# A change to a kernel

A Trainium2 kernel in raw Bass for eight cores. Each change is traced through the code before it is run; then its result is given, and at the end why.

## The inputs

From the reference program:

~~~python
kernel_name = 'mk_vit_tower_d1_tok_img512_r4_0fbce1'
~~~

The reference program's inputs, by name, type and shape, before any split over the cores:

~~~text
x: float32 [16, 128, 60, 108]
L0_tok_W: float32 [128, 6272]
L0_tok_b: float32 [128]
L0_attn_qkv_w: float32 [384, 128]
L0_attn_qkv_b: float32 [384]
L0_attn_out_w: float32 [128, 128]
L0_attn_out_b: float32 [128]
L0_ffn_ln1_g: float32 [128]
L0_ffn_ln1_b: float32 [128]
L0_ffn_Wq: float32 [128, 128]
L0_ffn_bq: float32 [128]
L0_ffn_Wk: float32 [128, 128]
L0_ffn_bk: float32 [128]
L0_ffn_Wv: float32 [128, 128]
L0_ffn_bv: float32 [128]
L0_ffn_Wo: float32 [128, 128]
L0_ffn_bo: float32 [128]
L0_ffn_gate_W: float32 [128, 8]
L0_ffn_gate_b: float32 [8]
L0_ffn_W1: float32 [8, 128, 512]
L0_ffn_b1: float32 [8, 512]
L0_ffn_W2: float32 [8, 512, 128]
L0_ffn_b2: float32 [8, 128]
~~~

## The kernel

This version passes the check below. Parts that the changes do not touch are left out, as marked.

~~~python
from contextlib import ExitStack
import numpy as np
import concourse.bass as bass
from concourse import mybir
F32 = mybir.dt.float32
F32R = mybir.dt.float32r
BF16 = mybir.dt.bfloat16
I32 = mybir.dt.int32
ALU = mybir.AluOpType
ACT = mybir.ActivationFunctionType
AX = mybir.AxisListType
CORES = 8
B_ALL, C, HI, WI = 16, 128, 60, 108
B = B_ALL // CORES
KH, STRIDE, PAD = 7, 3, 3
HO, WO = (HI + 2 * PAD - KH) // STRIDE + 1, (WI + 2 * PAD - KH) // STRIDE + 1
TAPS = KH * KH
L = HO * WO
HL = L // 2
H, HD = 8, C // 8
KB = 120
NB = L // KB
HB = NB // 2
GH = 4
NG = H // GH
# ... lines 26 to 35 stand in the diff
EPS = 1e-5
SCALE = 1.0 / float(HD) ** 0.5
SLOTS = KB
TILES = (L + E * (SLOTS - 1)) // SLOTS
GROUPS = ((0, 4), (4, 3), (7, 3), (10, 3))
assert GROUPS[-1][0] + GROUPS[-1][1] == TILES
GW = GROUPS[0][1] * SLOTS
# ... lines 43 to 47 left out
CHUNKS = (((0, 11), (11, 10), (21, 10)), ((27, 11), (38, 11), (49, 11)))
FIRST_ROW = (-PAD, STRIDE * HROWS - PAD)
CH = len(CHUNKS[0])
# ... lines 51 to 62 stand in the diff
MAX0_AT, MAX0_TAPS = 52, 38
ROWS_AFTER = 6
def unit(u):
    return u // NG % B, u // (NG * B), u % NG
# ... lines 67 to 92 stand in the diff
            step, _, hf = name.partition(".")
# ... lines 94 to 96 left out
        at = (u - 2 * n) * STEPS + s
        if -STEPS <= at < 4 * STEPS:
            yield i, l, at
def unit_stacked(u):
    return ((1, 0), (0, 1), (1, 1))[u // 2]
def chain_no(i, l):
    return l * B + i
# ... lines 104 to 118 left out
DVE_AT = (
# ... lines 120 to 125 left out
    {"add.0": (-3, 1), "centre.0": (-1, 1), "add.1": (2, 1), "centre.1": (3, 0), "split.0": (5, 1),
     "split.1": (6, 0), "choose": (8, 1), "place": (9, 1), "assign": (10, 0), "into.0": (10, 1),
# ... lines 128 to 137 stand in the diff
     "moved.2": (19, 1), "moved.3": (20, 1)},
    {"inverse.0": (-1, 1), "tokens.0": (2, 0), "inverse.1": (4, 1), "tokens.1": (5, 1), "exp": (8, 1),
     "moved.0": (11, 0), "load.0": (11, 1), "slots.0": (11, 1), "slots.1": (12, 0), "load.1": (12, 1),
     "load.2": (14, 1), "load.3": (14, 1), "moved.1": (15, 1), "moved.2": (19, 1), "moved.3": (22, 0),
# ... lines 142 to 151 stand in the diff
PICK_AT = 8
# ... lines 153 to 160 left out
def beside(table, u, s, place):
    for i, l, at in chains(u, s):
        for name, where in table[l + (l == ATT and i == B - 1)].items():
            if where == (at, place):
# ... lines 165 to 185 stand in the diff
        for half in range(2):
            use(f"conv{i}.{half}", "CV")
    for t in range(2 * TAPS):
        for step, n in first_chain(t):
# ... lines 190 to 199 stand in the diff
                use(name)
    for u in range(UNITS):
        for qh in range(2):
# ... lines 203 to 205 left out
    for u in range(UNITS + 4):
        for s in range(STEPS):
            for place in range(2):
                for step, n, i, l in beside(PE_AT, u, s, place):
# ... lines 210 to 216 stand in the diff
    return table
USES = slot_uses()
def slot(name):
    return USES[name][0]
def filled(name):
# ... lines 222 to 229 stand in the diff
    "q1": [C, C], "k1": [C, C], "v1": [C, C], "bv1": [KB, C], "o0": [C, NG, C], "o1": [C, NG, C],
    "gate_w": [C, E], "gate_b": [KB, NB, E], "key": [KB, NB, E], "b1": [C, E * FB], "b2": [1, E * C],
    "ones": [C, C], "earlier": [KB, KB], "steps": [KB, E, NB], "first": [KB, E, E], "last": [1, E, E],
# ... lines 233 to 239 stand in the diff
    with ExitStack() as ctx:
        def sb(name, shape, dt=F32):
            return ctx.enter_context(nc.sbuf_tensor(name, shape, dt))
        def psum(name, shape):
            return ctx.enter_context(nc.psum_tensor(name, shape, F32))
        def sem(name):
            return ctx.enter_context(nc.semaphore(name))
        def halves(ap):
# ... lines 248 to 268 stand in the diff
        expert = [sb(f"expert{i}", [1, TILES], I32) for i in range(B)]
# ... lines 270 to 277 stand in the diff
        row_parts = sb("row_parts", [KB, 2, NB, C], F32R)
        with ExitStack() as early:
            def sb_conv(name, shape, dt=F32):
                return early.enter_context(nc.sbuf_tensor(name, shape, dt, side="right"))
# ... lines 282 to 284 left out
            x_parts = sb_conv("x_parts", [C, 2, 2, XSIZE], F32R)
# ... lines 286 to 298 stand in the diff
        P = [halves(t[0:KB, :]) for t in P_all]
        w2_tile = [t[:, 0:FF].rearrange("p (f n) -> p f n", f=FB) for t in P_all[0:2]]
# ... lines 301 to 310 left out
        def raw_and_parts(m, hf, c):
            row0, rows = CHUNKS[hf][c]
# ... lines 313 to 327 stand in the diff
        w_high, w_split = sem("w_high"), sem("w_split")
        consts_loaded, late_loaded, cleared = sem("consts_loaded"), sem("late_loaded"), sem("cleared")
        raw_in = [sem(f"raw_in{n}") for n in range(len(raw_buffers))]
        x_high, x_split = sem("x_high"), sem("x_split")
        full = {s: sem(f"{s}_full") for s in BANKS}
# ... lines 333 to 342 stand in the diff
        gate_step, gate_exp = sem("gate_step"), sem("gate_exp")
        rows_high, rows_split = sem("rows_high"), sem("rows_split")
        w1_picked, w2_picked = sem("w1_picked"), sem("w2_picked")
        into_ready, back_ready, moved_back = sem("into_ready"), sem("back_ready"), sem("moved_back")
        out_high, out_split = sem("out_high"), sem("out_split")
        weighted_out, y_ready, stored = sem("weighted_out"), sem("y_ready"), sem("stored")
# ... lines 349 to 367 stand in the diff
            def load_rows(m, hf, c):
                row0, rows = CHUNKS[hf][c]
                n = (m * 2 + hf) * CH + c
                if n > 2:
                    sp.wait_ge(x_split, n - 1)
# ... lines 373 to 379 left out
            def load_late(experts):
                for e in experts:
                    sp.dma_start(w1[:, e, :], consts["w1"][:, e, :]).then_inc(late_loaded, 16)
                    sp.dma_start(w2[:, FB * e:FB * (e + 1), :], consts["w2"][:, FB * e:FB * (e + 1), :]).then_inc(late_loaded, 16)
# ... lines 384 to 389 left out
            for name in LOADS:
                sp.dma_start(K[name][:], consts[name]).then_inc(consts_loaded, 16)
            for m, hf in ((0, 1), (1, 0), (1, 1)):
# ... lines 393 to 401 stand in the diff
                sp.dma_start(out[i], y[i][:]).then_inc(stored, 16)
            sp.wait_ge(stored, B * 16)
        @block.tensor
        def _(pe):
            def mm(out_ap, lhsT, rhs, start=True, stop=True, **kw):
                return nc.tensor.matmul(out_ap, lhsT, rhs, start=start, stop=stop, skip_group_check=True, **kw)
            def free(use):
                pe.wait_ge(read[slot(use)], before(use))
# ... lines 410 to 451 left out
            def out_half(l, i, hf):
# ... lines 453 to 457 left out
                for g in range(NG):
                    last = mm(half(use), K[f"o{a}"][:, g, :], on[g][:, cols(hf)], start=(g == 0), stop=(g == NG - 1))
# ... lines 460 to 509 stand in the diff
                pe.wait_ge(tok_ready, i * 2 + hf + 1)
                free(use)
# ... lines 512 to 560 left out
            def down(i, t):
# ... lines 562 to 570 left out
                last.then_inc(full[slot(use)], 1)
            def bring_back(i, t):
                n = i * TILES + t
                pe.wait_ge(out_split, n + 1)
# ... lines 575 to 581 stand in the diff
                                  start=(t == 0 and part == 0), stop=(t == TILES - 1 and part == 1))
                last.then_inc(moved_back, 1)
            pe.wait_ge(cleared, CLEARED)
# ... lines 585 to 588 left out
            for t in range(2 * TAPS):
                conv_tap(1, t // TAPS, t % TAPS)
                for step, hf in first_chain(t):
# ... lines 592 to 595 left out
                    else:
# ... lines 597 to 606 stand in the diff
                        out_half(l, i, n)
                    elif step == "mean":
# ... lines 609 to 619 left out
                    elif step in ("slots", "weights"):
# ... lines 621 to 648 stand in the diff
                        stage(*tile_at(g - lag))
# ... lines 650 to 652 left out
        def _(act):
# ... lines 654 to 667 left out
            def evacuate(i, name, hf):
# ... lines 669 to 671 left out
                nc.scalar.activation(qk[:, z, cols(hf)], half(use), ACT.Identity, bias=vec(f"{name}1")).then_inc(read[slot(use)], 1)
            def high(i, a, hf):
                c = chain_no(i, a)
                if a == 0:
                    act.wait_ge(rope_ready, (2 * i + hf + 1) * 2)
# ... lines 677 to 703 stand in the diff
                k = u * 2 + qh
# ... lines 705 to 707 left out
                nc.scalar.activation(sums[:], sums[:], ACT.Exp, scale=-1.0).then_inc(inverse_ready, 1)
# ... lines 709 to 749 left out
            nc.scalar.activation(minus[:], K["ident"][0:KB, 0:KB], ACT.Copy, scale=-1.0).then_inc(minus_ready, 1)
            evac_conv(0, 0)
            evac_conv(0, 1)
            for hf in range(2):
# ... lines 754 to 767 stand in the diff
                for t in group_tiles(g):
                    picked[i, t] = nc.scalar.value_load(expert[i][:, t:t + 1], min_val=0, max_val=E - 1)
            def chain_steps(u, s, place):
                for step, n, i, l in beside(ACT_AT, u, s, place):
                    if step == "inverse":
                        inverse_deviation(l, i, n)
                    elif step in PIECES:
# ... lines 775 to 782 stand in the diff
                        gate_exps(i)
# ... lines 784 to 789 left out
                    elif step == "load":
# ... lines 791 to 818 stand in the diff
                    hidden(*tile_at(g))
# ... lines 820 to 824 left out
        def _(dve):
# ... lines 826 to 853 left out
            def turn(i, name, hf):
# ... lines 855 to 866 left out
                if turned:
                    for part in (name[0], name):
                        use = f"{part}0.{i}.{hf}"
                        dve.wait_ge(read[slot(use)], filled(use))
                    nc.vector.tensor_tensor(qk[:, z, cols(hf)], xc[:, cols(hf)], sq[:, cols(hf)], ALU.add).then_inc(rope_ready, 1)
# ... lines 872 to 878 stand in the diff
                                        K[f"bv{l}"][:, :].rearrange("p (h d) -> p h d", d=HD).unsqueeze(1).to_broadcast([KB, HB, H, HD]),
# ... lines 880 to 897 stand in the diff
                hold(dve)
                nc.vector.stream_shuffle(sums[:], o_sb[:], [HD + r % HD for r in range(32)]).then_inc(sums_ready, 1)
# ... lines 900 to 952 left out
                nc.vector.tensor_tensor(share, tiles.unsqueeze(1).to_broadcast([KB, E, E]), K["first"][:], ALU.mult).then_inc(gate_step, 1)
# ... lines 954 to 968 left out
                nc.vector.tensor_tensor(share[0:1], tiles[0:1].unsqueeze(1).to_broadcast([1, E, E]), K["last"][:], ALU.mult).then_inc(gate_step, 1)
# ... lines 970 to 988 left out
            def into_slots(i, g):
# ... lines 990 to 992 left out
                    dve.wait_ge(full["CV"], filled(use))
# ... lines 994 to 1001 stand in the diff
                if t == 0:
                    dve.wait_ge(read["CV"], filled(f"slots.1.{i}"))
                if n >= 3:
                    dve.wait_ge(moved_back, n - 2)
                nc.vector.tensor_scalar(back[n % 3][:], slot_line[i], K["slot_no"][:, t:t + 1], None, ALU.is_equal).then_inc(back_ready, 1)
# ... lines 1007 to 1049 left out
            def chain_steps(u, s, place):
                for step, n, i, l in beside(DVE_AT, u, s, place):
# ... lines 1052 to 1069 left out
                    elif step == "diagonal":
# ... lines 1071 to 1088 stand in the diff
                if tile_at(g):
# ... lines 1090 to 1098 left out
        def _(pool):
            for hf in range(2):
                for part in range(2):
                    t = x_part(hf, part).bitcast(F32)
                    pad, inner = ((slice(0, PAD), slice(PAD, XROWS)), (slice(XROWS - 1, XROWS), slice(0, XROWS - 1)))[hf]
                    nc.gpsimd.memset(t[:, pad, :, :], 0.0).then_inc(cleared, 1)
# ... lines 1105 to 1145 stand in the diff
                if p >= 0:
                    pool.wait_ge(full["CV"], filled(f"out{p // B + 1}.{p % B}.{qh}"))
                hold(pool)
                nc.gpsimd.tensor_tensor(on[u % NG][:, cols(qh)], o_sb[:], sums[:], ALU.mult).then_inc(on_ready, 1)
# ... lines 1150 to 1153 left out
            ones(0)
# ... lines 1155 to 1164 stand in the diff
            def chain_steps(u, s):
                for where in range(2):
# ... lines 1167 to 1174 stand in the diff
                n = i * TILES + t
# ... lines 1176 to 1179 left out
                if n >= 2:
                    use = f"up{(n - 2) // TILES}.{(n - 2) % TILES}"
                    pool.wait_ge(full[slot(use)], filled(use))
                    hold(pool)
# ... lines 1184 to 1191 stand in the diff
                    if s == NB + 2:
# ... lines 1193 to 1207 left out
def layouts(p):
# ... lines 1209 to 1218 left out
    def rows(v):
        return np.broadcast_to(v, (KB, C))
    def const(shape, values):
        return np.broadcast_to(np.asarray(values, np.float32), shape)
# ... lines 1223 to 1228 left out
    consts = {
# ... lines 1230 to 1240 left out
        "ones": const((C, C), 1.0), "earlier": np.triu(np.ones((KB, KB), np.float32), 1),
# ... lines 1242 to 1248 stand in the diff
def kernel(**inputs):
# ... lines 1250 to 1263 left out
~~~

## The check

Each version is built for the chip and then run in the instruction-level simulator with its race detector on. The run must end, and the outputs must be finite and agree with the reference within bounds. A version can fail by a data race, a semaphore race, a deadlock, NaN or inf, wrong values, a read of memory that it has not written, or a refusal by the build. The simulator fills memory that was never written with NaN and refuses most reads of bytes that still belong to an earlier tile.

## Change 1, to the kernel above

~~~diff
--- before.py
+++ after.py
@@ -26,10 +26,9 @@
 ATT = 2
 UNITS = ATT * B * NG
 STEPS = 2 * NB
-PAIRS = GH * NB
-MAXIMA = 2 * PAIRS
-HEAD_MAXIMA = 2 * NB
-RING = 6
+GP = GH // 2
+MAXIMA = GP * NB * 2
+RING = 3
 NP = 4
 E, FF = 8, 4 * C
 FB = FF // C
@@ -51,12 +50,14 @@
 RAW_ROWS = 11
 W_CHUNKS = ((0, 8), (8, 16), (16, 24), (24, 32), (32, 40), (40, TAPS))
 BIG_TAPS = 40
-TERMS = ((0, 0), (0, 1), (1, 0), (1, 1), (0, 2), (2, 0))
-FIRST_LOW = 4
+TERMS = ((0, 0), (0, 1), (1, 0))
 SROWS = HD * len(TERMS)
-MAXROW = C - 3
-STACK_IN = 16 * len(TERMS)
-PART_STEPS = 5
+MAX_PARTS = 2
+TROWS = C // 2
+KROWS = SROWS + MAX_PARTS
+STACK_IN = 2 * 16 * len(TERMS)
+ROWS_IN = 16 * GH
+PIECE = HL // 2
 PIECES = ("q", "qp", "k", "kp", "v")
 FIRST_AT = {"mean.0": 4, "mean.1": 5, "var.0": 11, "var.1": 12} | {
     f"{name}.{hf}": 18 + len(PIECES) * hf + n for hf in range(2) for n, name in enumerate(PIECES)}
@@ -67,26 +68,24 @@
 def first_max(t):
     lo, hi = (min(max(0, at - MAX0_AT), MAX0_TAPS) for at in (t, t + 1))
     return range(lo * MAXIMA // MAX0_TAPS, hi * MAXIMA // MAX0_TAPS)
-AHEAD = (0, 0, 0, 0, 0, 0, 2, 0)
-MAX_STEPS = ((0, 10), (1, 9))
-def first_heads(t):
-    ready = {j: next(tap for tap in range(2 * TAPS) if HEAD_MAXIMA * (j + 1) - 1 in first_max(tap)) + ROWS_AFTER for j in range(GH)}
-    return [j for j in range(GH) if min(ready[j], 2 * TAPS) == t]
+ROWS0_AT = MAX0_AT + MAX0_TAPS + ROWS_AFTER
+EVEN_STEPS, ODD_STEPS, ROWS_LAG = (0, 9), (9, 19), 1
+def max_steps(v):
+    if v == 1:
+        return 0, 9
+    start, end = ODD_STEPS if v % 2 else EVEN_STEPS
+    base = (v - 1 - v % 2) * STEPS
+    return base + start, base + end
 def next_max(u, s):
-    if u + 1 >= UNITS:
-        return range(0), range(0)
-    start, steps = MAX_STEPS[u % 2]
-    n = MAXIMA - AHEAD[u]
-    lo, hi = min(max(s - start, 0), steps), min(max(s + 1 - start, 0), steps)
-    return range(AHEAD[u] if s == 0 else 0), range(AHEAD[u] + lo * n // steps, AHEAD[u] + hi * n // steps)
-def heads_of(*maxima):
-    return [n // HEAD_MAXIMA for some in maxima for n in some if n % HEAD_MAXIMA == HEAD_MAXIMA - 1]
-def heads_in(u, s):
-    if s == 0 and u == 0:
-        return 0, range(0)
-    if s == 0:
-        return u, heads_of(*next_max(u - 1, STEPS - 1))
-    return u + 1, heads_of(*next_max(u, s - 1))
+    at, found = u * STEPS + s, []
+    for v in range(1, UNITS):
+        start, end = max_steps(v)
+        if start <= at < end:
+            lo, hi = ((at + d - start) * MAXIMA // (end - start) for d in range(2))
+            found += [(v, n) for n in range(lo, hi)]
+    return found
+def rows_at(u, s):
+    return [v for v in range(1, UNITS) if max_steps(v)[1] - 1 + ROWS_LAG == u * STEPS + s]
 def first_chain(t):
     for name, at in FIRST_AT.items():
         if at == t:
@@ -128,10 +127,9 @@
      "diagonal.0": (11, 0), "into.1": (13, 0), "into.2": (15, 1), "into.3": (19, 0), "diagonal.1": (23, 0)},
 )
 ACT_AT = (
-    {"inverse.0": (2, 0), "inverse.1": (3, 0), "high.0": (5, 1), "middle.0": (7, 0), "high.1": (8, 1),
-     "middle.1": (9, 1)},
-    {"inverse.0": (0, 0), "q.0": (1, 0), "k.0": (2, 0), "high.0": (2, 1), "middle.0": (4, 0),
-     "inverse.1": (5, 0), "q.1": (7, 0), "k.1": (8, 0), "high.1": (8, 1), "middle.1": (9, 0)},
+    {"inverse.0": (2, 0), "inverse.1": (3, 0), "high.0": (5, 1), "high.1": (8, 1)},
+    {"inverse.0": (0, 0), "q.0": (1, 0), "k.0": (2, 0), "high.0": (2, 1),
+     "inverse.1": (5, 0), "q.1": (7, 0), "k.1": (8, 0), "high.1": (8, 1)},
     {"inverse.0": (0, 0), "tokens.0": (3, 1), "inverse.1": (5, 0), "tokens.1": (6, 0), "exp": (10, 1),
      "slots.0": (14, 0), "load.0": (14, 1), "slots.1": (15, 0), "load.1": (15, 1), "weights.0": (16, 0),
      "load.2": (16, 1), "weights.1": (17, 0), "load.3": (17, 1), "moved.0": (18, 0), "moved.1": (19, 0),
@@ -142,10 +140,8 @@
      "weights.0": (24, 0), "weights.1": (25, 1)},
 )
 POOL_AT = (
-    {"normalise.0": (2, 1), "normalise.1": (3, 0), "rest.0": (6, 0), "low.0": (7, 0), "rest.1": (8, 1),
-     "low.1": (9, 1)},
-    {"normalise.0": (0, 0), "rest.0": (2, 1), "low.0": (4, 0), "normalise.1": (5, 1), "rest.1": (8, 1),
-     "low.1": (9, 1)},
+    {"normalise.0": (2, 1), "normalise.1": (3, 0), "low.0": (6, 0), "low.1": (8, 1)},
+    {"normalise.0": (0, 0), "low.0": (2, 1), "normalise.1": (5, 1), "low.1": (8, 1)},
     {"normalise.0": (0, 1), "normalise.1": (5, 1)},
     {"normalise.0": (-1, 1), "normalise.1": (5, 1)},
 )
@@ -165,21 +161,18 @@
                 step, _, number = name.partition(".")
                 yield step, int(number or 0), i, l
 GATE_STEPS, HOT_STEP, SLOT_STEP, EXPERT_STEP, SPREAD_STEP = 22, 6, 15, 20, 21
-def row_uses(u, heads):
-    return [f"rows{u}.{j}.{hf}" for j in heads for hf in range(2)]
 def step_uses(u, s):
-    ahead, more = ([f"max{u + 1}.{n}" for n in some] for some in next_max(u, s))
-    rows = row_uses(*heads_in(u, s))
-    order = ahead + (rows if s == 0 else [])
-    for j in range(GH):
-        order += [f"s{u}.{s}.{j}"] + more[j:j + 1]
-    return order + more[GH:] + (rows if s else [])
+    some = [f"max{v}.{n}" for v, n in next_max(u, s)]
+    order = []
+    for pp in range(GP):
+        order += [f"s{u}.{s}.{pp}"] + some[pp:pp + 1]
+    return order + some[GP:] + [f"rows{v}" for v in rows_at(u, s)]
 def slot_uses():
     table, used, ring = {}, {}, 0
     def use(name, at=None):
         nonlocal ring
         if at is None:
-            at, ring = f"T{ring % RING}", ring + 1
+            at, ring = f"D{ring % RING}", ring + 1
         table[name] = (at, used.get(at, 0))
         used[at] = used.get(at, 0) + 1
     for i in range(B):
@@ -190,10 +183,8 @@
             use(f"{step}0.0.{n}")
         for n in first_max(t):
             use(f"max0.{n}")
-        for name in row_uses(0, first_heads(t)):
-            use(name)
-    for name in row_uses(0, first_heads(2 * TAPS)):
-        use(name)
+        if t == ROWS0_AT:
+            use("rows0")
     for u in range(UNITS):
         for s in range(STEPS):
             for name in step_uses(u, s):
@@ -210,7 +201,6 @@
                     use(names.get(step, step + "{l}.{i}.{n}").format(n=n, i=i, l=l), "CV")
     for i in range(B):
         use(f"acc{i}", "T4")
-        table.setdefault("ring_end", ("T5", used["T5"]))
         for t in range(TILES):
             use(f"up{i}.{t}", f"T{t % 2}")
             use(f"down{i}.{t}", f"T{2 + t % 2}")
@@ -222,8 +212,10 @@
     return USES[name][1] + 1
 def before(name):
     return USES[name][1]
-def pair_no(u, s, pair):
-    return (u * STEPS + s) * 2 + pair
+def pair_no(u, s, pp):
+    return (u * STEPS + s) * GP + pp
+def unit_pairs(g):
+    return range(GP * g, GP * (g + 1))
 LOADS = {
     "vecs": [C, 12], "mean_w": [C, C], "q0": [C, C], "qp0": [C, C], "k0": [C, C], "kp0": [C, C], "v0": [C, C],
     "cos": [C, L], "sin": [C, L], "bv0": [KB, C], "ident": [C, C],
@@ -233,7 +225,7 @@
     "tile_no": [1, TILES, E], "slot_no": [KB, TILES],
 }
 LATE_EXPERTS = (range(0, 3), range(3, 6), range(6, E))
-LATE = {"w1": [C, E, FF], "w2": [C, E * FB, C], "iota": [KB, TILES * SLOTS]}
+LATE = {"w1": [C, E, FF], "w2": [C, E * FB, C], "iota": [KB, GW]}
 VEC = {n: k for k, n in enumerate(
     ["conv_b", "q0", "qp0", "k0", "kp0", "q1", "k1", "o0", "o1", "ln_g", "ln_b", "eps"])}
 def build(nc, x, w_conv, consts, out):
@@ -248,21 +240,24 @@
             return ap.rearrange("p (a b) -> p a b", a=2)
         def cols(hf):
             return slice(hf * HL, (hf + 1) * HL)
-        ring = psum("ring", [128, RING, 512])
-        BANKS = {f"T{n}": ring[:, n:n + 1, :] for n in range(RING)}
+        ring = psum("ring", [128, 2 * RING, 512])
+        BANKS = {f"D{n}": ring[:, 2 * n:2 * n + 2, :] for n in range(RING)}
+        BANKS |= {f"T{n}": ring[:, n:n + 1, :] for n in range(2 * RING)}
         BANKS |= {"O": psum("O", [128, 1, 512]), "CV": psum("CV", [128, 1, 512])}
         results = ring[:, 4:6, 0:HL]
         def bank(use):
             return BANKS[slot(use)][:, 0, :]
         def half(use):
             return BANKS[slot(use)][:, 0, 0:HL]
+        def both(use):
+            return BANKS[slot(use)][:, :, 0:HL]
         K = {name: sb(name, shape) for name, shape in LOADS.items()}
         qk = sb("qk", [C, 2, L])
         hc = [sb(f"hc{i}", [C, L]) for i in range(B)]
         nx = [sb(f"nx{i}", [C, L]) for i in range(B)]
         xc, sq = sb("xc", [C, L]), sb("sq", [C, L])
-        rm = [sb(f"rm{n}", [KB, PAIRS, 2]) for n in range(2)]
-        rmp, minus = sb("rmp", [KB, PAIRS, C - SROWS], BF16), sb("minus", [KB, KB], BF16)
+        rm = [sb(f"rm{n}", [KB, GH, NB, 2]) for n in range(2)]
+        rmp, minus = sb("rmp", [KB, NB, GH, MAX_PARTS], F32R), sb("minus", [KB, KB], F32R)
         gt, gs = sb("gt", [KB, 6, NB, E]), sb("gs", [KB, 6, NB])
         gx, tiles_of = sb("gx", [KB, 2, E * E]), sb("tiles_of", [KB, 3, E])
         ends, chosen = sb("ends", [1, TILES, E]), sb("chosen", [1, TILES])
@@ -270,8 +265,12 @@
         with ExitStack() as early:
             def sb_early(name, shape, dt=F32):
                 return early.enter_context(nc.sbuf_tensor(name, shape, dt))
-            big = sb_early("big", [C, 2 * H * L], BF16)
-            parts = sb_early("parts", [C, 6, L], BF16)
+            w_staged = sb_early("w_staged", [C, BIG_TAPS * C])
+        with ExitStack() as early:
+            def sb_early(name, shape, dt=F32):
+                return early.enter_context(nc.sbuf_tensor(name, shape, dt))
+            big = sb_early("big", [C, H // 2, 2, L], F32R)
+            parts = sb_early("parts", [C, 4, L], F32R)
             v_first = sb_early("v_first", [KB, NB * H * 32])
         into = [sb(f"into{n}", [KB, NB, GW], F32R) for n in range(2)]
         back = [sb(f"back{n}", [SLOTS, L], F32R) for n in range(3)]
@@ -286,13 +285,14 @@
         def sb_late(name, shape, dt=F32):
             return ctx.enter_context(nc.sbuf_tensor(name, shape, dt, side="right"))
         w1, w2 = sb_late("w1", [C, E, FF]), sb_late("w2", [C, E * FB, C])
-        stack_second = sb_late("stack_second", [C, 2 * H * L], BF16)
+        stack_second = sb_late("stack_second", [C, H // 2, 2, L], F32R)
+        max_line = sb_late("max_line", [GH * MAX_PARTS, L], F32R)
         P_all = [sb_late(f"P{n}", [C, 2 * HL]) for n in range(NP)]
         v_second = sb_late("v_second", [KB, NB * H * 32])
         on = [sb_late(f"on{g}", [C, L]) for g in range(NG)]
         o_sb, sums = sb_late("o_sb", [C, HL]), sb_late("sums", [C, HL])
         h1, tok = ([sb_late(f"{name}{i}", [C, L]) for i in range(B)] for name in ("h1", "tok"))
-        iota = sb_late("iota", [KB, TILES * SLOTS])
+        iota = sb_late("iota", [KB, GW])
         sorted_tok = [sb_late(f"sorted_tok{i}", [C, TILES * SLOTS]) for i in range(B)]
         w1_tile, b2_tile = sb_late("w1_tile", [C, 2, FF]), sb_late("b2_tile", [1, 2, C])
         moved = [sb_late(f"moved{n}", [SLOTS, 2, C], F32R) for n in range(2)]
@@ -313,15 +313,14 @@
             n, r = (m * 2 + hf) * CH + c, row0 - FIRST_ROW[hf]
             src = raw_buffers[raw_use(n)[0]][:, 0:rows, :].rearrange("p r (w s) -> p r s w", s=STRIDE)
             return src, *(x_part(hf, part)[:, r:r + rows, :, 1:1 + WI // STRIDE] for part in range(2))
-        stack = [t[:, :].rearrange("p (s h n) -> p s h n", h=H, s=2) for t in (big, stack_second)]
+        stack = [big, stack_second]
         V = [t[:, :].rearrange("p (b h d) -> p b h d", h=H, d=32) for t in (v_first, v_second)]
-        bigf = big[:, :].bitcast(F32)
-        w_raw = [bigf[:, 0:BIG_TAPS * C], qk[:, :, :].rearrange("p a b -> p (a b)")[:, 0:(TAPS - BIG_TAPS) * C]]
+        w_raw = [w_staged[:, :], qk[:, :, :].rearrange("p a b -> p (a b)")[:, 0:(TAPS - BIG_TAPS) * C]]
         diagonal, slot_line = qk[0:KB, 0, :], [qk[0:KB, 1, :], nx[0][0:KB, :]]
         weight_line = [K["cos"], K["sin"]]
         y = hc
         def part_of(n, hf):
-            return parts[:, n:n + 4:3, cols(hf)]
+            return parts[:, n:n + 3:2, cols(hf)]
         def vec(name):
             return K["vecs"][:, VEC[name]:VEC[name] + 1]
         w_in = [sem(f"w_in{c}") for c in range(len(W_CHUNKS))]
@@ -333,10 +332,11 @@
         read = {s: sem(f"{s}_read") for s in BANKS}
         sq_ready, log_ready, rstd_ready, n_ready = sem("sq_ready"), sem("log_ready"), sem("rstd_ready"), sem("n_ready")
         rope_ready = sem("rope_ready")
-        high_ready, rest_ready, mid_ready, low_ready = (sem(f"{n}_ready") for n in ("high", "rest", "mid", "low"))
+        high_ready, low_ready = sem("high_ready"), sem("low_ready")
         ones_ready = sem("ones_ready")
-        stacked = [sem(f"stacked{h}") for h in range(H)]
+        stacked = [sem(f"stacked{p}") for p in range(H // 2)]
         maxima_ready, rowmax_part, minus_ready = sem("maxima_ready"), sem("rowmax_part"), sem("minus_ready")
+        rows_in = sem("rows_in")
         pv_done = sem("pv_done")
         sums_ready, sums_log, inverse_ready, on_ready = sem("sums_ready"), sem("sums_log"), sem("inverse_ready"), sem("on_ready")
         tok_ready = sem("tok_ready")
@@ -349,19 +349,27 @@
         held = {nc.vector.engine: sem("held_vector"), nc.gpsimd.engine: sem("held_gpsimd")}
         ALL_CONSTS = 16 * len(LOADS)
         X_CLEARED = 3 * 2 * 2
-        CLEARED = X_CLEARED + 2
+        CLEARED = X_CLEARED + 1
         LATE_LOADED = 16 * (2 * E + 1)
         def hold(eng):
             eng.sem_inc(held[eng.engine], 1)
         def stack_heads(sp, i, a):
-            c = chain_no(i, a)
-            sp.wait_ge(mid_ready, 2 * (c + 1))
+            if a == 0:
+                sp.wait_ge(ones_ready, i + 1)
+            sp.wait_ge(low_ready, 2 * (chain_no(i, a) + 1))
             for h in range(H):
+                p, row = h // 2, TROWS * (h % 2)
                 for r, (qp, kp) in enumerate(TERMS):
-                    if h == 0 and r == FIRST_LOW:
-                        sp.wait_ge(low_ready, 2 * (c + 1))
-                    sp.dma_start(stack[i][HD * r:HD * (r + 1), :, h, :],
-                                 parts[HD * h:HD * (h + 1), qp:4 + kp:3 + kp - qp, :]).then_inc(stacked[h], 16)
+                    sp.dma_start(stack[i][row + HD * r:row + HD * (r + 1), p, :, :],
+                                 parts[HD * h:HD * (h + 1), qp:3 + kp:2 + kp - qp, :]).then_inc(stacked[p], 16)
+        def stack_maxima(sp, u):
+            i, a, g = unit(u)
+            use = f"rows{u}"
+            sp.wait_ge(read[slot(use)], filled(use))
+            for j in range(GH):
+                row = TROWS * (j % 2) + SROWS
+                sp.dma_start(stack[i][row:row + MAX_PARTS, GP * g + j // 2, 0, :],
+                             max_line[MAX_PARTS * j:MAX_PARTS * (j + 1), :]).then_inc(rows_in, 16)
         block = ctx.enter_context(nc.Block())
         @block.sync
         def _(sp):
@@ -393,9 +401,12 @@
                 for c in range(CH):
                     load_rows(m, hf, c)
             stack_heads(sp, 0, 0)
-            for u in range(0, UNITS - 2, 2):
-                stack_heads(sp, *unit_stacked(u))
-                load_late(LATE_EXPERTS[u // 2])
+            for u in range(0, UNITS, 2):
+                stack_maxima(sp, u)
+                stack_maxima(sp, u + 1)
+                if u < UNITS - 2:
+                    stack_heads(sp, *unit_stacked(u))
+                    load_late(LATE_EXPERTS[u // 2])
             sp.dma_start(iota[:], consts["iota"]).then_inc(late_loaded, 16)
             for i in range(B):
                 sp.wait_ge(y_ready, i + 1)
@@ -460,50 +471,53 @@
                 last.then_inc(full["CV"], 1)
             def maxima(u, n):
                 i, a, g = unit(u)
-                pair, hf = divmod(n, 2)
-                h, qb = GH * g + pair // NB, pair % NB
-                use = f"max{u}.{n}"
-                if n % HEAD_MAXIMA == 0:
-                    pe.wait_ge(stacked[h], (chain_no(i, a) + 1) * STACK_IN)
-                free(use)
-                mm(half(use)[0:KB, :], stack[i][0:SROWS, 0, h, qb * KB:(qb + 1) * KB],
-                   stack[i][0:SROWS, 1, h, cols(hf)]).then_inc(full[slot(use)], 1)
-            def max_rows(u, j):
-                if (u, j) == (0, 0):
+                pp, qb, hf = n // (2 * NB), n // 2 % NB, n % 2
+                p, use = GP * g + pp, f"max{u}.{n}"
+                if n % (2 * NB) == 0:
+                    pe.wait_ge(stacked[p], (chain_no(i, a) + 1) * STACK_IN)
+                free(use)
+                for r in range(2):
+                    rows = slice(TROWS * r, TROWS * r + SROWS)
+                    last = mm(both(use)[0:KB, r, :], stack[i][rows, p, 0, qb * KB:(qb + 1) * KB],
+                              stack[i][rows, p, 1, cols(hf)], tile_position=(TROWS * r, 0))
+                last.then_inc(full[slot(use)], 1)
+            def max_rows(u):
+                if u == 0:
                     pe.wait_ge(minus_ready, 1)
-                pe.wait_ge(rowmax_part, (u * GH + j + 1) * PART_STEPS)
-                for hf in range(2):
-                    use = f"rows{u}.{j}.{hf}"
-                    free(use)
-                    for b in range(HB):
-                        last = mm(bank(use)[SROWS:C, b * KB:(b + 1) * KB], rmp[:, j * NB + HB * hf + b, :], minus[:],
-                                  tile_position=(0, SROWS))
-                    last.then_inc(full[slot(use)], 1)
-            def scores(u, s, j):
+                pe.wait_ge(rowmax_part, (u + 1) * MAX_PARTS)
+                use = f"rows{u}"
+                free(use)
+                for b in range(NB):
+                    last = mm(both(use)[0:GH * MAX_PARTS, b // HB, b % HB * KB:(b % HB + 1) * KB],
+                              rmp[:, b, :, :].rearrange("p j n -> p (j n)"), minus[:])
+                last.then_inc(full[slot(use)], 1)
+            def scores(u, s, pp):
                 i, a, g = unit(u)
                 qh, kb = divmod(s, NB)
-                use, h = f"s{u}.{s}.{j}", GH * g + j
-                if s == 0:
-                    pe.wait_ge(ones_ready, i + 1)
-                    for name in row_uses(u, [j]):
-                        pe.wait_ge(read[slot(name)], filled(name))
-                free(use)
-                mm(half(use)[0:KB, :], stack[i][:, 1, h, kb * KB:(kb + 1) * KB],
-                   stack[i][:, 0, h, cols(qh)]).then_inc(full[slot(use)], 1)
-            def weighted(u, s):
+                use, p = f"s{u}.{s}.{pp}", GP * g + pp
+                if s == 0 and pp == 0:
+                    pe.wait_ge(rows_in, (u + 1) * ROWS_IN)
+                free(use)
+                for r in range(2):
+                    rows = slice(TROWS * r, TROWS * r + KROWS)
+                    last = mm(both(use)[0:KB, r, :], stack[i][rows, p, 1, kb * KB:(kb + 1) * KB],
+                              stack[i][rows, p, 0, cols(qh)], tile_position=(TROWS * r, 0))
+                last.then_inc(full[slot(use)], 1)
+            def weighted(u, s, piece):
                 i, a, g = unit(u)
                 qh, kb = divmod(s, NB)
                 use = f"o{u}.{qh}"
-                if kb == 0:
+                if kb == 0 and piece == 0:
                     free(use)
+                for pp in range(GP) if piece == 0 else ():
+                    prob = f"s{u}.{s}.{pp}"
+                    pe.wait_ge(read[slot(prob)], filled(prob))
+                at = slice(PIECE * piece, PIECE * (piece + 1))
                 for j in range(GH):
-                    prob = f"s{u}.{s}.{j}"
-                    pe.wait_ge(read[slot(prob)], filled(prob))
-                for j in range(GH):
-                    last = mm(BANKS["O"][32 * j:32 * (j + 1), 0, 0:HL], V[i][:, kb, GH * g + j, :],
-                              P[pair_no(u, s, j // 2) % NP][:, j % 2, :], start=(kb == 0), stop=(kb == NB - 1),
+                    last = mm(BANKS["O"][32 * j:32 * (j + 1), 0, at], V[i][:, kb, GH * g + j, :],
+                              P[pair_no(u, s, j // 2) % NP][:, j % 2, at], start=(kb == 0 and piece == 0), stop=(kb == NB - 1),
                               tile_position=(0, 32 * j))
-                    if j % 2:
+                    if j % 2 and piece == 1:
                         last.then_inc(pv_done, 1)
             def token_rows(i, hf):
                 use = f"tokens.{hf}.{i}"
@@ -575,7 +589,6 @@
                 pe.wait_ge(back_ready, n + 1)
                 if t == 0:
                     free(f"acc{i}")
-                    free("ring_end")
                 for hf in range(2):
                     for part in range(2):
                         last = mm(results[:, hf, :], moved[n % 2][:, part, :], back[n % 3][:, cols(hf)],
@@ -597,10 +610,8 @@
                         project(0, 0, step, hf)
                 for n in first_max(t):
                     maxima(0, n)
-                for j in first_heads(t):
-                    max_rows(0, j)
-            for j in first_heads(2 * TAPS):
-                max_rows(0, j)
+                if t == ROWS0_AT:
+                    max_rows(0)
             def chain_steps(u, s, place):
                 for step, n, i, l in beside(PE_AT, u, s, place):
                     if step == "out":
@@ -621,28 +632,26 @@
                         line(i, step, n, SPREAD_STEP if step == "slots" else SPREAD_STEP + 1)
                     elif step == "move":
                         move(i, n)
+            def before_step(u, s, piece):
+                if (u, s) != (0, 0):
+                    weighted(*((u, s - 1) if s else (u - 1, STEPS - 1)), piece)
             for u in range(UNITS):
                 for s in range(STEPS):
-                    ahead, more = next_max(u, s)
-                    of, heads = heads_in(u, s)
-                    for n in ahead:
-                        maxima(u + 1, n)
-                    for j in heads if s == 0 else ():
-                        max_rows(of, j)
-                    for j in range(GH):
-                        scores(u, s, j)
-                        for n in more[j:j + 1]:
-                            maxima(u + 1, n)
-                        if j == 1:
+                    some = next_max(u, s)
+                    for pp in range(GP):
+                        scores(u, s, pp)
+                        for v, n in some[pp:pp + 1]:
+                            maxima(v, n)
+                        before_step(u, s, pp)
+                        if pp == 0:
                             chain_steps(u, s, 0)
-                    if (u, s) != (0, 0):
-                        weighted(*((u, s - 1) if s else (u - 1, STEPS - 1)))
-                    for n in more[GH:]:
-                        maxima(u + 1, n)
-                    for j in heads if s else ():
-                        max_rows(of, j)
+                    for v, n in some[GP:]:
+                        maxima(v, n)
+                    for v in rows_at(u, s):
+                        max_rows(v)
                     chain_steps(u, s, 1)
-            weighted(UNITS - 1, STEPS - 1)
+            for piece in range(2):
+                weighted(UNITS - 1, STEPS - 1, piece)
             for g in range(TAIL_STEPS + TILES + 2):
                 for lag, stage in enumerate((up, down, bring_back)):
                     if tile_at(g - lag):
@@ -677,27 +686,23 @@
                 else:
                     use = f"k1.{i}.{hf}"
                     act.wait_ge(read[slot(use)], filled(use))
-                for h in range(H) if hf == 0 else ():
-                    act.wait_ge(stacked[h], c * STACK_IN)
+                for p in range(H // 2) if hf == 0 else ():
+                    act.wait_ge(stacked[p], c * STACK_IN)
                 nc.scalar.activation(part_of(0, hf), qk[:, :, cols(hf)], ACT.Copy).then_inc(high_ready, 1)
-            def middle(i, a, hf):
-                act.wait_ge(rest_ready, 2 * chain_no(i, a) + hf + 1)
-                nc.scalar.activation(part_of(1, hf), qk[:, :, cols(hf)], ACT.Copy).then_inc(mid_ready, 1)
-            def rows(u, j):
-                i, a, g = unit(u)
-                for hf, use in enumerate(row_uses(u, [j])):
-                    act.wait_ge(full[slot(use)], filled(use))
-                    nc.scalar.activation(stack[i][SROWS:C, 0, GH * g + j, cols(hf)], half(use)[SROWS:C, :],
-                                         ACT.Copy).then_inc(read[slot(use)], 1)
-            def exps(u, s, j):
-                n, use = pair_no(u, s, j // 2), f"s{u}.{s}.{j}"
-                if n >= NP and j % 2 == 0:
+            def rows(u):
+                use = f"rows{u}"
+                act.wait_ge(rows_in, u * ROWS_IN)
+                act.wait_ge(full[slot(use)], filled(use))
+                nc.scalar.activation(halves(max_line[:, :]), both(use)[0:GH * MAX_PARTS], ACT.Copy).then_inc(read[slot(use)], 1)
+            def exps(u, s, pp):
+                n, use = pair_no(u, s, pp), f"s{u}.{s}.{pp}"
+                if n >= NP:
                     act.wait_ge(pv_done, n - (NP - 1))
                 act.wait_ge(full[slot(use)], filled(use))
-                nc.scalar.activation(P[n % NP][:, j % 2, :], half(use)[0:KB, :], ACT.Exp, scale=SCALE).then_inc(read[slot(use)], 1)
+                nc.scalar.activation(P[n % NP], both(use)[0:KB], ACT.Exp, scale=SCALE).then_inc(read[slot(use)], 1)
             def evac_out(u, qh):
                 k = u * 2 + qh
-                act.wait_ge(pv_done, (k + 1) * 2 * NB)
+                act.wait_ge(pv_done, (k + 1) * GP * NB)
                 act.wait_ge(on_ready, k)
                 nc.scalar.activation(o_sb[:], half(f"o{u}.{qh}"), ACT.Copy).then_inc(read["O"], 1)
             def invert_sums(u, qh):
@@ -754,14 +759,9 @@
                 inverse_deviation(0, 0, hf)
             for hf in range(2):
                 high(0, 0, hf)
-                middle(0, 0, hf)
             evac_conv(1, 0)
-            for t in range(2 * TAPS):
-                for j in first_heads(t):
-                    rows(0, j)
+            rows(0)
             evac_conv(1, 1)
-            for j in first_heads(2 * TAPS):
-                rows(0, j)
             picked = {}
             def load(i, g):
                 act.wait_ge(gate_step, i * GATE_STEPS + EXPERT_STEP)
@@ -775,8 +775,6 @@
                         evacuate(i, step, n)
                     elif step == "high":
                         high(i, l, n)
-                    elif step == "middle":
-                        middle(i, l, n)
                     elif step == "tokens":
                         tokens(i, n)
                     elif step == "exp":
@@ -791,28 +789,23 @@
                         load(i, n)
             for u in range(UNITS):
                 for s in range(STEPS):
-                    of, heads = heads_in(u, s)
-                    for j in heads if s == 0 else ():
-                        rows(of, j)
                     exps(u, s, 0)
-                    exps(u, s, 1)
                     if u and s == 1:
                         invert_sums(u - 1, 1)
                     if s == NB + 2:
                         invert_sums(u, 0)
                     chain_steps(u, s, 0)
-                    exps(u, s, 2)
-                    exps(u, s, 3)
+                    exps(u, s, 1)
                     if u and s == 0:
                         evac_out(u - 1, 1)
                     if s == NB:
                         evac_out(u, 0)
-                    for j in heads if s else ():
-                        rows(of, j)
+                    for v in rows_at(u, s):
+                        rows(v)
                     chain_steps(u, s, 1)
             evac_out(UNITS - 1, 1)
             invert_sums(UNITS - 1, 1)
-            act.wait_ge(pv_done, 2 * UNITS * STEPS)
+            act.wait_ge(pv_done, GP * UNITS * STEPS)
             pick_second(0, 0)
             for g in range(TAIL_STEPS + TILES):
                 if tile_at(g):
@@ -872,7 +865,7 @@
             def values(l, i, hf):
                 use = f"v{l}.{i}.{hf}"
                 if l:
-                    dve.wait_ge(pv_done, (i * NG + NG) * 2 * STEPS)
+                    dve.wait_ge(pv_done, (i * NG + NG) * GP * STEPS)
                 dve.wait_ge(full[slot(use)], filled(use))
                 nc.vector.tensor_tensor(V[i][:, HB * hf:HB * (hf + 1), :, 0:HD],
                                         bank(use)[0:KB, 0:HB * C].rearrange("p (b h d) -> p b h d", h=H, d=HD),
@@ -880,18 +873,18 @@
                                         ALU.add).then_inc(read[slot(use)], 1)
             def reduce_rows(u, n):
                 use = f"max{u}.{n}"
+                pp, qb, hf = n // (2 * NB), n // 2 % NB, n % 2
                 if n == 0 and u >= 2:
-                    dve.wait_ge(rowmax_part, (u - 1) * GH * PART_STEPS)
+                    dve.wait_ge(rowmax_part, (u - 1) * MAX_PARTS)
                 dve.wait_ge(full[slot(use)], filled(use))
-                nc.vector.tensor_reduce(rm[u % 2][:, n // 2, n % 2:n % 2 + 1], half(use)[0:KB, :], AX.X,
+                nc.vector.tensor_reduce(rm[u % 2][:, 2 * pp:2 * pp + 2, qb, hf:hf + 1], both(use)[0:KB], AX.X,
                                         ALU.max).then_inc(read[slot(use)], 1)
-                if n % HEAD_MAXIMA == HEAD_MAXIMA - 1:
-                    for m in range(n + 1 - HEAD_MAXIMA, n + 1):
+                if n == MAXIMA - 1:
+                    for m in range(MAXIMA):
                         use = f"max{u}.{m}"
-                        if m + RING > n:
+                        if all(slot(f"max{u}.{k}") != slot(use) for k in range(m + 1, MAXIMA)):
                             dve.wait_ge(read[slot(use)], filled(use))
-                    pairs = slice(n // HEAD_MAXIMA * NB, (n // HEAD_MAXIMA + 1) * NB)
-                    whole, other = (rm[u % 2][:, pairs, hf] for hf in range(2))
+                    whole, other = (rm[u % 2][:, :, :, hf] for hf in range(2))
                     nc.vector.tensor_tensor(whole, whole, other, ALU.max).then_inc(maxima_ready, 1)
             def spread_sums(u, qh):
                 dve.wait_ge(read["O"], filled(f"o{u}.{qh}"))
@@ -994,8 +987,8 @@
                 if n == 0:
                     dve.wait_ge(late_loaded, LATE_LOADED)
                 for b in range(NB):
-                    last = nc.vector.tensor_scalar(into[g % 2][:, b, 0:tiles * SLOTS], iota[:, t0 * SLOTS:(t0 + tiles) * SLOTS],
-                                                   gs[:, 4, b:b + 1], None, ALU.is_equal)
+                    last = nc.vector.tensor_scalar(into[g % 2][:, b, 0:tiles * SLOTS], iota[:, 0:tiles * SLOTS],
+                                                   gs[:, 4, b:b + 1], float(-t0 * SLOTS), ALU.subtract, ALU.is_equal)
                 last.then_inc(into_ready, 1)
             def back_from(i, t):
                 n = i * TILES + t
@@ -1071,18 +1064,16 @@
                         spread(i, n)
             for u in range(UNITS):
                 for s in range(STEPS):
-                    ahead, more = next_max(u, s)
-                    for n in ahead:
-                        reduce_rows(u + 1, n)
-                    for n in more[:2]:
-                        reduce_rows(u + 1, n)
+                    some = next_max(u, s)
+                    for v, n in some[:1]:
+                        reduce_rows(v, n)
                     if u and s == 1:
                         spread_sums(u - 1, 1)
                     if s == NB + 1:
                         spread_sums(u, 0)
                     chain_steps(u, s, 0)
-                    for n in more[2:]:
-                        reduce_rows(u + 1, n)
+                    for v, n in some[1:]:
+                        reduce_rows(v, n)
                     chain_steps(u, s, 1)
             spread_sums(UNITS - 1, 1)
             for g in range(TAIL_STEPS + TILES + 1):
@@ -1105,41 +1096,30 @@
                     nc.gpsimd.memset(t[:, inner, :, 0:1], 0.0).then_inc(cleared, 1)
                     nc.gpsimd.memset(t[:, inner, :, XCOLS - 1:XCOLS], 0.0).then_inc(cleared, 1)
             nc.gpsimd.memset(v_first[:], 1.0).then_inc(cleared, 1)
-            nc.gpsimd.memset(rmp[:], 0.0).then_inc(cleared, 1)
             def ones(i):
-                nc.gpsimd.memset(stack[i][SROWS:C, 1, :, :], 1.0).then_inc(ones_ready, 1)
-                pool.wait_ge(ones_ready, i + 1)
+                for row in (TROWS // 2, TROWS + TROWS // 2):
+                    last = nc.gpsimd.memset(stack[i][row:row + TROWS // 2, :, 1, :], 1.0)
+                last.then_inc(ones_ready, 1)
+            def row_max_parts(u):
+                pool.wait_ge(maxima_ready, u + 1)
+                if u:
+                    use = f"rows{u - 1}"
+                    pool.wait_ge(full[slot(use)], filled(use))
                 hold(pool)
-            def row_max_parts(u, j):
-                base = (u * GH + j) * PART_STEPS
-                pool.wait_ge(maxima_ready, u * GH + j + 1)
-                if u:
-                    for use in row_uses(u - 1, [j]):
-                        pool.wait_ge(full[slot(use)], filled(use))
+                whole = rm[u % 2][:, :, :, 0].rearrange("p j b -> p b j")
+                first, rest = (rmp[:, :, :, n] for n in range(MAX_PARTS))
+                nc.gpsimd.tensor_copy(first, whole).then_inc(rowmax_part, 1)
+                pool.wait_ge(rowmax_part, u * MAX_PARTS + 1)
                 hold(pool)
-                pairs = slice(j * NB, (j + 1) * NB)
-                whole = rm[u % 2][:, pairs, 0]
-                for n in range(3):
-                    part = rmp[:, pairs, MAXROW - SROWS + n]
-                    nc.gpsimd.tensor_copy(part, whole).then_inc(rowmax_part, 1)
-                    pool.wait_ge(rowmax_part, base + 2 * n + 1)
-                    hold(pool)
-                    if n < 2:
-                        nc.gpsimd.tensor_tensor(whole, whole, part, ALU.subtract).then_inc(rowmax_part, 1)
-                        pool.wait_ge(rowmax_part, base + 2 * n + 2)
-                        hold(pool)
+                nc.gpsimd.tensor_tensor(rest, whole, first.bitcast(F32), ALU.subtract).then_inc(rowmax_part, 1)
             def normalise(l, i, hf):
                 pool.wait_ge(rstd_ready, chain_no(i, l) * 2 + hf + 1)
                 hold(pool)
                 nc.gpsimd.tensor_tensor(nx[i][:, cols(hf)], xc[:, cols(hf)], sq[:, cols(hf)], ALU.mult).then_inc(n_ready, 1)
-            def rest(i, a, hf):
+            def low(i, a, hf):
                 pool.wait_ge(high_ready, 2 * chain_no(i, a) + hf + 1)
                 hold(pool)
-                nc.gpsimd.tensor_tensor(qk[:, :, cols(hf)], qk[:, :, cols(hf)], part_of(0, hf), ALU.subtract).then_inc(rest_ready, 1)
-            def low(i, a, hf):
-                pool.wait_ge(mid_ready, 2 * chain_no(i, a) + hf + 1)
-                hold(pool)
-                nc.gpsimd.tensor_tensor(part_of(2, hf), qk[:, :, cols(hf)], part_of(1, hf), ALU.subtract).then_inc(low_ready, 1)
+                nc.gpsimd.tensor_tensor(part_of(1, hf), qk[:, :, cols(hf)], part_of(0, hf).bitcast(F32), ALU.subtract).then_inc(low_ready, 1)
             def scale_out(u, qh):
                 k, p = u * 2 + qh, u // NG - 1
                 pool.wait_ge(inverse_ready, k + 1)
@@ -1155,10 +1135,8 @@
             normalise(0, 0, 0)
             normalise(0, 0, 1)
             for hf in range(2):
-                rest(0, 0, hf)
                 low(0, 0, hf)
-            for j in range(GH):
-                row_max_parts(0, j)
+            row_max_parts(0)
             pool.wait_ge(full["CV"], filled("conv1.1"))
             hold(pool)
             nc.gpsimd.memset(v_second[:], 1.0).then_inc(cleared, 1)
@@ -1167,8 +1145,6 @@
                     for step, n, i, l in beside(POOL_AT, u, s, where):
                         if step == "normalise":
                             normalise(l, i, n)
-                        elif step == "rest":
-                            rest(i, l, n)
                         elif step == "low":
                             low(i, l, n)
             def pick_weights(i, t):
@@ -1184,8 +1160,9 @@
                 nc.gpsimd.tensor_copy(w1_tile[:, n % 2:n % 2 + 1, :], w1[:, bass.ds(picked, 1), :]).then_inc(w1_picked, 1)
             for u in range(UNITS):
                 for s in range(STEPS):
-                    for j in heads_of(*next_max(u, s)):
-                        row_max_parts(u + 1, j)
+                    for v, n in next_max(u, s):
+                        if n == MAXIMA - 1:
+                            row_max_parts(v)
                     chain_steps(u, s)
                     if u and s == 1:
                         scale_out(u - 1, 1)
@@ -1242,7 +1219,7 @@
         "steps": const((KB, E, NB), SLOTS * np.arange(NB)), "first": const((KB, E, E), SLOTS * (e[None, :] < e[:, None])),
         "last": const((1, E, E), e[None, :] <= e[:, None]), "tile_no": const((1, TILES, E), np.arange(TILES)[:, None]),
         "slot_no": const((KB, TILES), np.arange(TILES)[None, :] * SLOTS + np.arange(KB)[:, None]),
-        "iota": const((KB, TILES * SLOTS), np.arange(TILES * SLOTS)),
+        "iota": const((KB, GW), np.arange(GW)),
     }
     w_conv = p["L0_tok_W"].reshape(C, C, TAPS).transpose(1, 2, 0)
     return w_conv, consts
~~~

### Trace

1. The diff, in order.
 - Constants: RING 6 to 3 double slots, GP=2, MAXIMA=24, three TERMS, SROWS=48, TROWS=64, KROWS=50, STACK_IN=96, ROWS_IN=64.
 - Schedule: `max_steps`, `next_max`, `rows_at`; `middle` and `rest` leave the tables.
 - Slots: D0..D2 alias banks T0..T5; `ring_end` goes.
 - SBUF: `w_staged` aliases `big`; `big`, `parts`, `stack_second`, `rmp`, `minus` and the new `max_line` are F32R; `iota` shrinks to GW.
 - Semaphores: `mid_ready` and `rest_ready` go, `stacked` is per pair, `rows_in` is new, CLEARED is 13.
 - SP: `stack_heads` per pair, new `stack_maxima`.
 - PE: row-tiled `maxima` and `scores`, one `max_rows` per unit, `weighted` in two pieces.
 - ACT, DVE, Pool: matching `rows`, `exps`, `reduce_rows`, `row_max_parts`, `low`, `ones`.

2. Shapes: HO=20, WO=36, L=720, HL=360, NB=6, STEPS=12, UNITS=8, TILES=13. `big` is 4*2*720*4=23040 bytes, as before. `parts` goes from 8640 to 11520. The early region is 23040+11520+6144=40704, and `into`+`back`+`row_parts` over the same place is 23040+8640+12288=43968, still larger. On the right, `max_line` adds 2880 and `iota` gives back 4320. `rmp` loses 1344, `minus` gains 240. Space does not grow.

3. Do row tiles share a bank? `both(use)[0:KB, r, :]` puts tile row 0 in bank 2n and tile row 64 in bank 2n+1, 360 fp32 each (1440 of 2048 bytes). The Trainium skill's PSUM page objects only to different row tiles in one bank, so the two banks close it.

4. `weighted` pieces: PIECE=180. Piece 0 at kb=0 carries `start`, clearing the bits of bank O for each quadrant j. Piece 1 at kb=0 has no start, finds clear bits in columns 180..359 and overwrites; it runs before kb=1. Later kb add in both. `pv_done` rises at j=1 and j=3 of piece 1 only: 2 per step, GP. `exps` on pair n waits n-3, the count after pair n-4. Consistent.

5. Maxima schedule. v=1: steps 0..9, rows at 9. v=2: 12..21, rows at 21. v=3: 21..31, rows at 31. v=6: 60..69; v=7: 69..79, rows at 79, scores at 84. SP order is maxima 0, 1, heads (1,0), maxima 2, 3, heads (0,1), maxima 4, 5, heads (1,1), maxima 6, 7. Rows 5 are at 55, low of chain 3 is at 56, the heads follow, and the need is at 60. No cycle shows. The call of `ones(1)` is left out; `stack_heads` now waits for it through `ones_ready`, so its place cannot be judged.

6. Counters. `stacked[p]` receives 2 heads times 3 terms times 16 = 96 per chain; `high` waits c*96 on all four before `parts` is rewritten. `rows_in` receives 64 per unit, and `rows(u)` waits u*64 before overwriting `max_line`, so two units are never in flight together. `rowmax_part` gets 2 per unit and the wait `(u - 1) * MAX_PARTS` covers unit u-2.

7. Does the tail write banks still being read? T semaphores start fresh. Unit 7 has only score uses, and `weighted` waits `read[slot(prob)]` for every one, the last before `for g in range(TAIL_STEPS ...`. The three D slots are therefore read out, which also stands in for the removed `free("ring_end")`.

8. `max_line` lies over convolution memory and `rows(0)` writes it before `evac_conv(1, 1)`. It starts 16384+16384+23040=55808 bytes from the right end. The convolution buffers below `x_parts` are on left-out lines, so whether those bytes are dead at tap 96 is not decided. Likewise `row_parts` now covers `parts[3]`; PE waits `stacked[3]` at unit 6 step 2 for maxima 12 of unit 7, ahead of ACT's `tokens.0` at (3,1).

9. Operand mapping. `parts[.., qp:3+kp:2+kp-qp, :]` gives {0,2}, {0,3}, {1,2}: q part and k part as TERMS say. Row 48 plus n takes minus the maximum part and meets a one in slot 1. The head j to pair `GP*g + j//2`, half j%2 agrees on both sides. `rmp` is written as hi and rest for every [b, j] before `max_rows`. Any rounding of the row maximum shifts a whole softmax row and cancels.

10. Legality of the DMAs. The destination of `stack_heads` was BF16 from BF16. It is now
 `sp.dma_start(stack[i][row + HD * r:..., p, :, :], parts[HD * h:..., ...])` with `big`, `stack_second` and `parts` all F32R. `stack_maxima` does the same from `max_line`, F32R into F32R. The Trainium skill's DMA page ties a cast during DMA to the GpSimd queue, enforced at build time, and says that a float32r source is read as float32, so a float32r destination always casts. Both copies are on the SP queue.

11. Does a bitcast close it? `low` and `row_max_parts` write `.bitcast(F32)` on reads, and the x clears use `.bitcast(F32)` on F32R tiles. In the two DMA calls neither operand has one: `stack = [big, stack_second]` passes the F32R tensors themselves. Among the printed DMAs of the earlier code none has an F32R destination: constants and y are F32, stacks were BF16, and `into`, `back` and `x_parts` are filled by engines. The suspicion stays open towards failure. The first such call is `stack_heads(sp, 0, 0)`.

12. Other new operands: `memset` on an F32R stack slice at partitions 32 and 96, 32 rows each; the start partitions suit quadrants. The Trainium skill does not say whether a memset may write F32R.

13. Weighing. The schedule, counters, PSUM layout and head mapping hold together. The remaining unseen points (`ones(1)`, memory under `max_line`) are only possible faults. The F32R destination on an SP DMA is met while building, on every schedule, ahead of any run. The forecast is that the build refuses the kernel at the stacking DMA; the doubt is whether equal F32R types on both sides are let through.

Verdict before the run: the build refuses it (chance of passing: 30 in 100).

### Result

The version was refused by the build.

~~~text
ValueError: only gpsimd can initiate dmas that cast (dtypes that differ, or float32r to float32r), but attempted to cast in_=AP(tensor=SBTensorHandle(name='parts', shape=VecI64([128, 4, 720]), dtype=dt.float32r, base_partition=0, manual_sbuf_range=None, manual_base_name=None, donated_from=None), offset=0, ap=[[2880, 16], [1440, 2], [1, 720]], const_val=None, runtime_checks=(), dep_tracking_offset=None) to out=AP(tensor=SBTensorHandle(name='big', shape=VecI64([128, 4, 2, 720]), dtype=dt.float32r, base_partition=0, manual_sbuf_range=None, manual_base_name=None, donated_from=None), offset=0, ap=[[5760, 16], [720, 2], [1, 720]], const_val=None, runtime_checks=(), dep_tracking_offset=None)
  line 1238, in kernel: build(nc, ap["x"], ap["w_conv"], {k: ap[f"c_{k}"] for k in (*LOADS, *LATE)}, out)
  line 374, in build: @block.sync
  line 403, in _: stack_heads(sp, 0, 0)
  line 363, in stack_heads: sp.dma_start(stack[i][row + HD * r:row + HD * (r + 1), p, :, :],
~~~

## Trying a fix

Steps 10 and 11 found it: `parts` and `big`, both `float32r`, meet in `stack_heads(sp, 0, 0)`, counted as a cast off gpsimd. Both operands need `.bitcast(F32)`; `stack_maxima` has the same slip, and the `ones` memset lacks the view that the x clears use.

~~~diff
--- before.py
+++ after.py
@@ -361,6 +361,6 @@
                 p, row = h // 2, TROWS * (h % 2)
                 for r, (qp, kp) in enumerate(TERMS):
-                    sp.dma_start(stack[i][row + HD * r:row + HD * (r + 1), p, :, :],
-                                 parts[HD * h:HD * (h + 1), qp:3 + kp:2 + kp - qp, :]).then_inc(stacked[p], 16)
+                    sp.dma_start(stack[i][row + HD * r:row + HD * (r + 1), p, :, :].bitcast(F32),
+                                 parts[HD * h:HD * (h + 1), qp:3 + kp:2 + kp - qp, :].bitcast(F32)).then_inc(stacked[p], 16)
         def stack_maxima(sp, u):
             i, a, g = unit(u)
@@ -369,6 +369,6 @@
             for j in range(GH):
                 row = TROWS * (j % 2) + SROWS
-                sp.dma_start(stack[i][row:row + MAX_PARTS, GP * g + j // 2, 0, :],
-                             max_line[MAX_PARTS * j:MAX_PARTS * (j + 1), :]).then_inc(rows_in, 16)
+                sp.dma_start(stack[i][row:row + MAX_PARTS, GP * g + j // 2, 0, :].bitcast(F32),
+                             max_line[MAX_PARTS * j:MAX_PARTS * (j + 1), :].bitcast(F32)).then_inc(rows_in, 16)
         block = ctx.enter_context(nc.Block())
         @block.sync
@@ -1099,5 +1099,5 @@
             def ones(i):
                 for row in (TROWS // 2, TROWS + TROWS // 2):
-                    last = nc.gpsimd.memset(stack[i][row:row + TROWS // 2, :, 1, :], 1.0)
+                    last = nc.gpsimd.memset(stack[i][row:row + TROWS // 2, :, 1, :].bitcast(F32), 1.0)
                 last.then_inc(ones_ready, 1)
             def row_max_parts(u):
~~~

Each DMA now has F32 on both sides, so no cast remains, and it moves the bits that the engines already wrote as F32R. Offsets, counts and space stay the same. The 1.0 of the memset is exact in either type. What remains is what the first refusal hid: a rule on who may produce F32R matmul operands, the place of `ones(1)`, and the memory under `max_line`. Passing is more likely than not. Chance of passing: 70 in 100.

The patched version failed with a data race.

~~~text
RaceCondition: Serialization hazard (Pool instruction with Q7 core 0 writing SBUF partitions 32-47 then Pool instruction with Q7 core 2 writing SBUF partitions 32-47): the earlier instruction is Pool instruction #18 and engine Pool is only synchronized with Pool instructions through #17 when the current instruction issues; two Q7 cores both reading, or both writing, the same 16 SBUF partitions at the same time can corrupt data and hang the Pool engine (seen on trn2 hardware). Make the Pool engine wait for the earlier instruction's completion before it issues the current one.
Earlier instruction:
I-7457 :  PL Memset out=[dt.float32@big_set+185040:[[5760, 32], [1440, 4], [1, 720]]] mode=Const constant=1065353216 
Current instruction:
[cut]
~~~

### A second try, on top of the first

The first cause was right: the casts are gone, and a Pool hazard that the refusal hid now shows. Pool #18 is a memset of 32 partitions by 4 by 720 on `big`, whose core 0 writes partitions 32-47, so it is the row 32 memset of `ones(0)`. The current instruction is cut. The row 96 memset reaches only partitions 96-127; `normalise(0, 0, 0)` follows, starts at partition 0, and its core 2 writes 32-47, so it is likely meant. Its `rstd_ready` wait covers no memset, and Pool is synchronized through #17 only. Change 1 deleted the `ones_ready` wait and `hold(pool)` from `ones`. The row 96 memset meets core 6 likewise. Restoring both lines after the increment covers both memsets and both calls of `ones`, whatever follows them.

~~~diff
--- before.py
+++ after.py
@@ -1101,4 +1101,6 @@
                     last = nc.gpsimd.memset(stack[i][row:row + TROWS // 2, :, 1, :].bitcast(F32), 1.0)
                 last.then_inc(ones_ready, 1)
+                pool.wait_ge(ones_ready, i + 1)
+                hold(pool)
             def row_max_parts(u):
                 pool.wait_ge(maxima_ready, u + 1)
~~~

`ones_ready` rises once per call, so the wait for `i + 1` is met by Pool's own memset and cannot deadlock. It counts the second memset; the first is earlier on the same two cores, and the message's "through" suggests that the detector takes it along. The two memsets touch disjoint partitions. `row_max_parts` and `low` start at partition 0 and raise no such hazard. The unseen place of `ones(1)` and the memory under `max_line` remain risks. Chance of passing: 73 in 100.

The patched version passed the check.

The last run confirms both repairs under the check: the stacking copies build, and with the wait and `hold(pool)` back the race is gone; the patched version was not run on a chip. The patch cures the fault. It gives up only the overlap of these memsets with Pool's next instruction. The same wait after each call of `ones` would also do. The first try says that both operands of the copies need the view. No run tested the view of the destination alone. No run tested the memset's bitcast alone either, and `ones(1)` stands on a left-out line. The second message's current instruction is cut, and some lines around `ones(0)` are left out, so that it is `normalise(0, 0, 0)` is inferred from its core 2 on partitions 32-47.

## Why change 1 failed

Only GpSimd may start a DMA that casts, and a float32r source is read as float32, so a float32r destination always casts. The rule is in the message and in the Trainium skill's DMA page. The stacks and their source were BF16 on both sides before the change, so the same copy was plain there.

The second fault has its own rule. The Trainium skill's GPSIMD page says that consecutive Pool instructions are no barrier between the Q7 cores. In a Pool compute instruction the cores are counted from the operand's start partition, so instructions with different start partitions can put two cores on the same 16 partitions. Before the change, `ones` ended with that wait, which protected its memset at partition 96. The new `ones` starts at partitions 32 and 96 and lost it.

On a chip. The build refuses this version, so no program exists and nothing reaches a chip.

The trace in hindsight. The forecast was right; steps 10 and 11 decided it, by the dtype of the destination and the absence of a bitcast in the two calls.

Step 2 fails at "23040+8640+12288=43968, still larger". `row_parts` is 2*6*128*4 = 6144 bytes, so that sum is 37824, below the early region's 40704. The early region therefore sets the size and grows by 2880. With +2880 and -4320 on the right, and -1344 and +240 for `rmp` and `minus`, these differences, counted over the full extent of that region, sum to +336 bytes, against "Space does not grow". The runs show that it still fits.

Step 12 looked at the start partitions of the new memsets but only at how they suit quadrants, and step 1 lists `ones` as matching without its lost wait. That was the second fault, which the build's refusal hid.

The first result settles the doubt whether equal F32R types are let through: they are not. Whether a memset may write F32R stays open, since the patched version views that slice as F32. The patched version passes, so `ones(1)` in step 5 and the memory under `max_line` in step 8 raised no fault in the check, though both rest on left-out lines.

To carry over. When a change turns buffers to float32r, list every DMA that writes them and its issuing queue: one not started from GpSimd may not have a float32r destination, even if source and destination have the same dtype. Viewing both operands as F32, as the repair does, passes the build. When a change drops a wait between Pool instructions, compare their start partitions: different starts can put two Q7 cores on the same 16 partitions.
